# A change to a kernel

A Trainium2 kernel in raw Bass. Each change is traced through the code before it is run; then its result is given, and at the end why.

## The inputs

From the reference program:

~~~python
kernel_name = 'mk_adj_preln_d2_adj_r2_4b2689'
~~~

The reference program's inputs, by name, type and shape:

~~~text
x: float32 [4096, 128]
adj: float32 [4096, 4096]
L0_gnn_kernel: float32 [128, 128]
L0_gnn_bias: float32 [128]
L0_gnn_beta: float32 [4096]
L1_gnn_W_msg: float32 [128, 128]
L1_gnn_b_msg: float32 [128]
L1_gnn_W_q: float32 [128, 128]
L1_gnn_W_k: float32 [128, 128]
L1_gnn_gate_bias: float32 []
L1_gnn_W_upd: float32 [256, 128]
L1_gnn_b_upd: float32 [128]
L1_gnn_ln_gamma: float32 [128]
L1_gnn_ln_beta: float32 [128]
~~~

## The kernel

This version passes the check below. Parts that the changes do not touch are left out, as marked.

~~~python
import concourse.bass as bass
from concourse import mybir
from contextlib import ExitStack
P = 128
N = 4096
F = 128
CHUNKS = N // P
BLOCKS = 4
W = N // BLOCKS
HALF = 512
SUBS = HALF // P
PAIRS = CHUNKS // 2
RING = 4
GATE_RING = 4
# ... lines 15 to 35 stand in the diff
    ctx = ExitStack()
    with ctx:
        def sb(name, shape, dt=F32):
            return ctx.enter_context(nc.sbuf_tensor(name, shape, dt))
        def pb(name, shape):
            return ctx.enter_context(nc.psum_tensor(name, shape, F32))
        def sem(name):
            return ctx.enter_context(nc.semaphore(name))
        adj = sb("adj", [P, RING, 2, W])
# ... lines 45 to 55 stand in the diff
        msg_lo = sb("msg_lo", [P, CHUNKS, F], F32R)
        msgt_hi = sb("msgt_hi", [P, N], F32R)
        msgt_lo = sb("msgt_lo", [P, N], F32R)
        agg_sb = sb("agg_sb", [P, W])
# ... lines 60 to 65 stand in the diff
        BIAS0, B_UPD, GAMMA, BETA_LN = (rows_sb[:, k * F:(k + 1) * F] for k in range(4))
        GATE_BIAS = rows_sb[:, 4 * F:4 * F + 1]
        cols_sb = sb("cols_sb", [P, CHUNKS + 1])
        B_MSG = cols_sb[:, CHUNKS:CHUNKS + 1]
        g_hi = sb("g_hi", [P, F], F32R)
        g_lo = sb("g_lo", [P, F], F32R)
        ident = sb("ident", [P, P])
# ... lines 73 to 86 stand in the diff
        w_landed = sem("w_landed")
        rows_landed = sem("rows_landed")
        cols_landed = sem("cols_landed")
        adj_landed = [sem(f"adj_landed{r}") for r in range(RING)]
        consts_ready = sem("consts_ready")
# ... lines 92 to 95 left out
        eps_added = sem("eps_added")
        rstd_ready = sem("rstd_ready")
        shift_ready = sem("shift_ready")
        h_ready = sem("h_ready")
        h_hi_ready = sem("h_hi_ready")
        h_lo_ready = sem("h_lo_ready")
        bias_added = sem("bias_added")
        g_ready = sem("g_ready")
        g_hi_ready = sem("g_hi_ready")
        g_lo_ready = sem("g_lo_ready")
# ... lines 106 to 112 stand in the diff
        inv_ready = sem("inv_ready")
        x1_ready = sem("x1_ready")
        h2_ready = sem("h2_ready")
        h2_turned = sem("h2_turned")
        h2t_ready = sem("h2t_ready")
# ... lines 118 to 123 left out
        msg_split = sem("msg_split")
        q_ready = sem("q_ready")
        q_hi_ready = sem("q_hi_ready")
        q_lo_ready = sem("q_lo_ready")
        logit_ready = sem("logit_ready")
# ... lines 129 to 135 stand in the diff
        summed = sem("summed")
        frelu_ready = sem("frelu_ready")
        norm_ready = sem("norm_ready")
        scaled = sem("scaled")
        out_stored = sem("out_stored")
        N_GROUPS = CHUNKS // GROUP
        HALVES = 2 * BLOCKS
        def sub(ap, e):
            return ap[:, e * P:(e + 1) * P]
        def half(ap, k):
            return ap[:, k * HALF:(k + 1) * HALF]
        def h_split(c, part):
            return part[:, SPLIT0.index(c) * F:(SPLIT0.index(c) + 1) * F]
        def half_nodes(ap, b, hb):
            return ap[:, bass.ds(b * (W // P) + hb * SUBS, SUBS), :]
        def half_cols(ap, b, hb):
            return ap[:, bass.ds(b * W + hb * HALF, HALF)]
        def pair_of(c):
            return (c // 2) % RING
# ... lines 155 to 160 stand in the diff
            return b * CHUNKS + (c - back + 1)
        block = ctx.enter_context(nc.Block())
        @block.sync
        def _(sp):
            for g in range(N_GROUPS):
                sp.dma_start(x1[:, g * GROUP:(g + 1) * GROUP, :], x[g]).then_inc(x_landed[g], 16)
            def load(layer, b, p, first=False):
                done = b * CHUNKS + 2 * (p - RING) + 2
                if first and p < RING:
                    if layer == 1:
                        sp.wait_ge(adj_used, BLOCKS * CHUNKS + done)
                elif layer == 0:
                    sp.wait_ge(adj_used, done)
                else:
                    sp.wait_ge(gate_ready, done)
                src = adj_t[bass.ds(b, 1), p].rearrange("o p g i -> (o p) g i")
                sp.dma_start(adj[:, p % RING, :, :], src).then_inc(adj_landed[p % RING], 16)
            for p in range(PAIRS):
                load(0, 0, p, first=True)
            with sp.Fori(1, BLOCKS) as b:
                for p in range(PAIRS):
                    load(0, b, p)
            for p in range(PAIRS):
                load(1, 0, p, first=True)
# ... lines 185 to 196 stand in the diff
            sp.wait_ge(out_stored, 16 * HALVES)
        @block.tensor
        def _(pe):
            def split_products(dst, w_hi, w_lo, m_hi, m_lo, start, stop, before_lo=None):
                for k, (wt, mv) in enumerate([(w_hi, m_hi), (w_lo, m_hi), (w_hi, m_lo)]):
                    if k == 2 and before_lo is not None:
                        before_lo()
                    for hf in range(2):
                        mm = pe.matmul(half(dst, hf), wt, mv(hf), start=start and k == 0, stop=stop and k == 2)
                return mm
            pe.wait_ge(w_landed, 16)
            pe.matmul(SCR0[:, 0:F], WQ_T, WK_T, start=True, stop=True).then_inc(g_ready, 1)
            def tile0(b, c, first):
                if first and c % GROUP == 0:
                    pe.wait_ge(h_ready, c // GROUP + 1)
                    pe.wait_ge(h_lo_ready, c // GROUP + 1)
                start, stop = c == 0, c == CHUNKS - 1
                if c in NATIVE0:
                    pe.wait_ge(deg_added, b * (CHUNKS - 1) + max(c, 1))
                    for hf in range(2):
                        if start and not first:
                            pe.wait_ge(sum_copied, 2 * (b - 1) + hf + 1)
                        mm = pe.matmul(half(agg_ps, hf), h_f32[:, NATIVE0.index(c), :],
                                       half(adj[:, pair_of(c), c % 2, :], hf), start=start, stop=stop)
                else:
                    s = SPLIT0.index(c)
                    pe.wait_ge(adj_hi_ready, b * NSPLIT + s + 1)
# ... lines 224 to 235 stand in the diff
                        if not (isinstance(b, int) and b == 0 and hb == 0):
                            pe.wait_ge(msg_split, r)
                            pe.wait_ge(msgt_copied, 2 * r)
                        else:
                            pe.wait_ge(g_lo_ready, 1)
                        if hb == 0:
                            for e in range(W // P):
                                pe.matmul(SCR1[:, e:e + 1], sub(deg_block, e), ones[:, 0:1], start=True, stop=True)
# ... lines 244 to 261 stand in the diff
                            mm = pe.transpose(sub(SCR0, e), sub(msgt_f, e), ident[:, :])
                        mm.then_inc(msg_turned, 1)
            def query(b_next):
                for k, (wt, mv) in enumerate([(g_hi, msgt_hi), (g_lo, msgt_hi), (g_hi, msgt_lo)]):
                    for hf in range(2):
                        mm = pe.matmul(half(scr, hf), wt[:, :], half_cols(mv, b_next, hf), start=k == 0, stop=k == 2)
                mm.then_inc(q_ready, 1)
            def logits(b, c, first):
                if c == 0:
                    pe.wait_ge(q_lo_ready, b + 1)
                if first and c in (0, 24, 28):
                    pe.wait_ge(msgt_split, HALVES if c == 28 else HALVES - 1 if c == 24 else HALVES - 2)
                free = prev(b, c, 2, first)
                if free is not None:
                    pe.wait_ge(sig_ready, free)
                par = b % 2
                split_products(logit_ps[:, c % 2, :], sub(msgt_hi, c), sub(msgt_lo, c),
                               lambda hf: half_cols(hq_hi, par, hf),
                               lambda hf: half_cols(hq_lo, par, hf), True, True).then_inc(logit_ready, 1)
            def aggregate(b, c, first):
                t = b * CHUNKS + c
                if c == 0:
# ... lines 284 to 304 stand in the diff
            pe.wait_ge(ident_ready, 1)
# ... lines 306 to 319 stand in the diff
            with pe.Fori(1, BLOCKS) as b:
                for c in range(CHUNKS):
                    logits(b, c, False)
                    if c >= LAG:
                        aggregate(b, c - LAG, False)
                    else:
                        aggregate(b - 1, CHUNKS - LAG + c, False)
                    epilogue1(b - 1, c)
                    if c == SL_Q:
                        pe.wait_ge(summed, 2 * b)
# ... lines 330 to 343 stand in the diff
                    dst = (h_f32[:, NATIVE0.index(c), :] if c in NATIVE0
                           else u1[:, g * NS + SPLIT_IN_GROUP.index(k), :])
                    i = act.activation(dst, x1[:, c, :], ACT.Relu, bias=shift[:, k:k + 1], scale=rstd[:, k:k + 1])
                i.then_inc(h_ready, 1)
                act.wait_ge(h_ready, g + 1)
# ... lines 349 to 356 stand in the diff
                if not (first and s < SPLIT_RING):
                    before = SPLIT0[s - SPLIT_RING] if s >= SPLIT_RING else SPLIT0[s - SPLIT_RING] - CHUNKS
                    act.wait_ge(adj_used, b * CHUNKS + before + 1)
                act.activation(tile_hi[:, s % SPLIT_RING, :], adj[:, pair_of(c), c % 2, :],
                               ACT.Copy).then_inc(adj_hi_ready, 1)
            def copy_sums(done, count, halves=(0, 1)):
# ... lines 363 to 386 stand in the diff
            def q_hi(b_next):
                act.wait_ge(q_ready, b_next + 1)
                act.activation(hq_hi[:, bass.ds((b_next % 2) * W, W)], scr[:, :], ACT.Copy).then_inc(q_hi_ready, 1)
            def square(b, c):
                landed(act, 1, b, c)
                pair = adj[:, pair_of(c), :, :]
                act.activation(pair, pair, ACT.Square).then_inc(squared, 1)
            def sigmoid(b, c, first):
                act.wait_ge(logit_ready, b * CHUNKS + c + 1)
                free = prev(b, c, GATE_RING, first)
                if free is not None:
                    act.wait_ge(gate_lo_ready, free)
                if first and c == 3:
                    act.wait_ge(projected, HALVES - 1)
                act.activation(gate[:, c % GATE_RING, :], logit_ps[:, c % 2, :], ACT.Sigmoid,
                               bias=GATE_BIAS, scale=float(F) ** -0.5).then_inc(sig_ready, 1)
            def gate_hi(b, c, first):
                act.wait_ge(gate_ready, b * CHUNKS + c + 1)
                free = prev(b, c, SPLIT_RING, first)
# ... lines 406 to 445 stand in the diff
                for c in range(CHUNKS):
# ... lines 447 to 455 stand in the diff
                    if c % 2 == 0 and c + 2 < CHUNKS:
                        square(b, c + 2)
# ... lines 458 to 500 stand in the diff
            dve.wait_ge(ident_ready, 1)
            def add_degree(b, c):
                landed(dve, 0, b, c)
                here = adj[:, pair_of(c), c % 2, :]
                if c // (W // P) == b:
                    e = c % (W // P)
                    dve.scalar_tensor_tensor(out=sub(here, e), in0=ident[:, :], scalar=cols_sb[:, c:c + 1],
                                             in1=sub(here, e), op0=ALU.mult, op1=ALU.add).then_inc(diag_added, 1)
# ... lines 509 to 511 left out
                before = adj[:, pair_of(0), 0, :] if c == 1 else deg_sum
                if b or c > 1:
                    dve.wait_ge(deg_added, b * (CHUNKS - 1) + c - 1)
                dst = deg_sum if c < CHUNKS - 1 else deg_block
                if c == CHUNKS - 1 and b > 0:
                    dve.wait_ge(projected, 2 * b - 1)
                dve.tensor_tensor(dst, before, here, ALU.add).then_inc(deg_added, 1)
            def adj_lo(b, c):
# ... lines 520 to 536 stand in the diff
                                out=x1[:, c, :], in0=sub(SCR0, e), scalar=inv_deg[:, hb * SUBS + e:hb * SUBS + e + 1],
# ... lines 538 to 555 stand in the diff
            def q_lo(b_next):
                dve.wait_ge(q_hi_ready, b_next + 1)
                at = bass.ds((b_next % 2) * W, W)
                dve.tensor_tensor(hq_lo[:, at], scr[:, :], hq_hi[:, at].bitcast(F32),
                                  ALU.subtract).then_inc(q_lo_ready, 1)
            def gates(b, c):
                t = b * CHUNKS + c
                dve.wait_ge(squared, b * PAIRS + c // 2 + 1)
                dve.wait_ge(sig_ready, t + 1)
                g = gate[:, c % GATE_RING, :]
                dve.tensor_tensor(g, g, adj[:, pair_of(c), c % 2, :], ALU.mult).then_inc(gate_ready, 1)
            def stats_wait(b, slot):
# ... lines 568 to 609 stand in the diff
                for c in range(CHUNKS):
                    stats_wait(b - 1, c)
                    gates(b, c)
                    if c >= 1:
# ... lines 614 to 625 stand in the diff
            pool.wait_ge(ident_zeroed, 1)
# ... lines 627 to 658 stand in the diff
    import concourse.bacc as _bacc
    from concourse import mybir as _mybir
    from concourse.bass_utils import run_bass_kernel_spmd as _run
    a = _np.asarray
    groups = CHUNKS // GROUP
    arrays = {
        "in_x": a(x).reshape(groups, GROUP, P, F).transpose(0, 2, 1, 3),
        "in_adj_t": a(adj).reshape(BLOCKS, W, PAIRS, 2, P).transpose(0, 2, 4, 3, 1),
        "in_weights": _np.stack([a(L0_gnn_kernel), a(L1_gnn_W_msg), a(L1_gnn_W_upd)[:F], a(L1_gnn_W_upd)[F:],
# ... lines 668 to 674 left out
    args = [nc.dram_tensor(k, v.shape, _mybir.dt.from_np(v.dtype), kind="ExternalInput").ap()
            for k, v in arrays.items()]
    out = nc.dram_tensor("out_0", (2 * BLOCKS, P, HALF), _mybir.dt.float32, kind="ExternalOutput").ap()
    gnn_kernel(nc, *args, out)
    got = _run(nc, [arrays], core_ids=[0]).results[0]["out_0"]
    return got.reshape(2 * BLOCKS, P, SUBS, F).transpose(0, 2, 1, 3).reshape(N, F)
~~~

## The check

Each version is built for the chip and then run in the instruction-level simulator with its race detector on. The run must end, and the outputs must be finite and agree with the reference within bounds. A version can fail by a data race, a semaphore race, a deadlock, NaN or inf, wrong values, a read of memory that it has not written, or a refusal by the build. The simulator fills memory that was never written with NaN and refuses most reads of bytes that still belong to an earlier tile.

## Change 1, to the kernel above

~~~diff
--- before.py
+++ after.py
@@ -15,21 +15,36 @@
 SPLIT_RING = 2
 LAG = 2
 GROUP = 8
-SPLIT_IN_GROUP = [3, 6]
+LO_BY_POOL = [0, 2, 4, 5, 7]
+LO_BY_DVE = [3]
+SPLIT_IN_GROUP = sorted(LO_BY_POOL + LO_BY_DVE)
+HI_BY_DVE = [1, 4, 6]
 NATIVE_IN_GROUP = [k for k in range(GROUP) if k not in SPLIT_IN_GROUP]
 NS, NN = len(SPLIT_IN_GROUP), len(NATIVE_IN_GROUP)
 SPLIT0 = [c for c in range(CHUNKS) if c % GROUP in SPLIT_IN_GROUP]
 NATIVE0 = [c for c in range(CHUNKS) if c % GROUP in NATIVE_IN_GROUP]
 NSPLIT = len(SPLIT0)
+POOL0 = [c for c in SPLIT0 if c % GROUP in LO_BY_POOL]
+DVE0 = [c for c in SPLIT0 if c % GROUP in LO_BY_DVE]
+DVE1 = [c for c in range(CHUNKS) if c % GROUP in HI_BY_DVE]
+ACT1 = [c for c in range(CHUNKS) if c not in DVE1]
 LN_EPS = 1e-5
 F32 = mybir.dt.float32
 F32R = mybir.dt.float32r
 ALU = mybir.AluOpType
 ACT = mybir.ActivationFunctionType
-EPI_START = [1, 12]
-(SL_PROJECT, SL_RESIDUAL, SL_SHIFT, SL_RELU, SL_TURN, SL_TURNED, SL_MESSAGE, SL_MSG_COPY,
- SL_MSG_LO, SL_MSG_TURN, SL_M_HI, SL_M_LO) = 0, 1, 2, 3, 4, 5, 6, 7, 8, 8, 9, 10
+class Slots:
+    def __init__(self, start, project, residual, shift, relu, turn, turned, message, msg_copy, msg_lo,
+                 msg_turn, m_hi, m_lo):
+        self.start, self.project, self.residual, self.shift, self.relu = start, project, residual, shift, relu
+        self.turn, self.turned, self.message, self.msg_copy, self.msg_lo = turn, turned, message, msg_copy, msg_lo
+        self.msg_turn, self.m_hi, self.m_lo = msg_turn, m_hi, m_lo
+IN_LAYER0 = Slots([1, 15], project=0, residual=3, shift=5, relu=5, turn=4, turned=7, message=6, msg_copy=9,
+                  msg_lo=10, msg_turn=8, m_hi=11, m_lo=12)
+IN_LAYER1 = Slots([1, 12], project=0, residual=1, shift=2, relu=3, turn=4, turned=5, message=6, msg_copy=7,
+                  msg_lo=8, msg_turn=8, m_hi=9, m_lo=10)
 FIN_START = [2, 12]
+FIN_START_LAST = [0, 1]
 (SL_UPDATE, SL_SUM, SL_FRELU, SL_FSTATS, SL_FSHIFT, SL_FNORM) = 1, 2, 3, 4, 6, 7
 SL_Q, SL_Q_HI, SL_Q_LO = 24, 25, 26
 def gnn_kernel(nc, x, adj_t, weights, rows, cols, out):
@@ -45,11 +60,11 @@
         gate = sb("gate", [P, GATE_RING, W])
         tile_hi = sb("tile_hi", [P, SPLIT_RING, W], F32R)
         tile_lo = sb("tile_lo", [P, SPLIT_RING, W], F32R)
-        deg_sum = gate[:, 2, :]
         deg_block = gate[:, 3, :]
         h_f32 = sb("h_f32", [P, len(NATIVE0), F])
-        hq_hi = sb("hq_hi", [P, 2 * W], F32R)
-        hq_lo = sb("hq_lo", [P, 2 * W], F32R)
+        HQ = max(2 * W, NSPLIT * F)
+        hq_hi = sb("hq_hi", [P, HQ], F32R)
+        hq_lo = sb("hq_lo", [P, HQ], F32R)
         x1 = sb("x1", [P, CHUNKS, F])
         u1 = sb("u1", [P, CHUNKS, F])
         msg_hi = sb("msg_hi", [P, CHUNKS, F], F32R)
@@ -60,6 +75,9 @@
         node_a = sb("node_a", [P, SUBS, F])
         node_b = sb("node_b", [P, HALF])
         msgt_f = sb("msgt_f", [P, HALF])
+        node_c = sb("node_c", [P, HALF])
+        fin_rows = [node_a[:, :, :], msgt_f[:, :].rearrange("p (a f) -> p a f", a=SUBS)]
+        fin_out = [node_b[:, :], node_c[:, :]]
         w_sb = sb("w_sb", [P, 6, F])
         W0, WMSG, WU_H, WU_A, WQ_T, WK_T = (w_sb[:, k, :] for k in range(6))
         rows_sb = sb("rows_sb", [P, 4 * F + 1])
@@ -73,14 +91,22 @@
         ones = sb("ones", [P, 1])
         minus_half = sb("minus_half", [P, GROUP])
         eps = sb("eps", [P, GROUP])
-        stats = sb("stats", [P, GROUP, 6])
-        mean_var = sb("mean_var", [P, GROUP, 2])
-        var_eps = sb("var_eps", [P, GROUP])
-        rstd = sb("rstd", [P, GROUP])
-        shift = sb("shift", [P, GROUP])
+        stats_sb = sb("stats_sb", [P, 2 * SUBS, 6])
+        mean_var_sb = sb("mean_var_sb", [P, 2 * SUBS, 2])
+        ve_sb = sb("ve_sb", [P, 3, 2 * SUBS])
+        def ln_half(hb):
+            rows_h = slice(hb * SUBS, (hb + 1) * SUBS)
+            return (stats_sb[:, rows_h, :], mean_var_sb[:, rows_h, :], ve_sb[:, 0, rows_h], ve_sb[:, 1, rows_h],
+                    ve_sb[:, 2, rows_h])
+        def ln_group(g):
+            room = gate[:, 0, 11 * GROUP * g:11 * GROUP * (g + 1)]
+            return (room[:, 0:6 * GROUP].rearrange("p (k s) -> p k s", s=6),
+                    room[:, 6 * GROUP:8 * GROUP].rearrange("p (k s) -> p k s", s=2),
+                    room[:, 8 * GROUP:9 * GROUP], room[:, 9 * GROUP:10 * GROUP], room[:, 10 * GROUP:11 * GROUP])
         inv_deg = sb("inv_deg", [P, W // P])
         agg_ps = pb("agg_ps", [P, W])
         logit_ps = pb("logit_ps", [P, 2, W])
+        deg_sum = logit_ps[:, 1, :]
         scr = pb("scr", [P, W])
         SCR0, SCR1 = scr[:, 0:HALF], scr[:, HALF:W]
         x_landed = [sem(f"x_landed{g}") for g in range(CHUNKS // GROUP)]
@@ -106,7 +132,8 @@
         diag_added = sem("diag_added")
         deg_added = sem("deg_added")
         adj_hi_ready = sem("adj_hi_ready")
-        adj_lo_ready = sem("adj_lo_ready")
+        adj_lo_pool = sem("adj_lo_pool")
+        adj_lo_dve = sem("adj_lo_dve")
         adj_used = sem("adj_used")
         sum_copied = sem("sum_copied")
         projected = sem("projected")
@@ -129,7 +156,8 @@
         sig_ready = sem("sig_ready")
         squared = sem("squared")
         gate_ready = sem("gate_ready")
-        gate_hi_ready = sem("gate_hi_ready")
+        gate_hi_act = sem("gate_hi_act")
+        gate_hi_dve = sem("gate_hi_dve")
         gate_lo_ready = sem("gate_lo_ready")
         gate_used = sem("gate_used")
         updated = sem("updated")
@@ -155,6 +183,16 @@
         def landed(eng, layer, b, c):
             eng.wait_ge(adj_landed[pair_of(c)],
                         (b + layer * BLOCKS) * (16 * PAIRS // RING) + 16 * (c // 2 // RING + 1))
+        def wait_adj_lo(eng, b, c):
+            if c in POOL0:
+                eng.wait_ge(adj_lo_pool, b * len(POOL0) + POOL0.index(c) + 1)
+            else:
+                eng.wait_ge(adj_lo_dve, b * len(DVE0) + DVE0.index(c) + 1)
+        def wait_gate_hi(eng, b, c):
+            if c in ACT1:
+                eng.wait_ge(gate_hi_act, b * len(ACT1) + ACT1.index(c) + 1)
+            else:
+                eng.wait_ge(gate_hi_dve, b * len(DVE1) + DVE1.index(c) + 1)
         def prev(b, c, back, first):
             if first and c < back:
                 return None
@@ -185,12 +223,12 @@
             def store(b, hb):
                 sp.wait_ge(scaled, 3 * (2 * b + hb + 1))
                 dst = out[bass.ds(2 * b + hb, 1)].rearrange("o p n -> (o p) n")
-                sp.dma_start(dst, node_b[:, :]).then_inc(out_stored, 16)
+                sp.dma_start(dst, fin_out[hb]).then_inc(out_stored, 16)
             with sp.Fori(1, BLOCKS) as b:
                 for p in range(PAIRS):
                     load(1, b, p)
                     for hb in range(2):
-                        if p == (FIN_START[hb] + SL_FNORM) // 2 + RING:
+                        if p == (FIN_START[hb] + SL_FNORM + 3) // 2 + RING:
                             store(b - 1, hb)
             for hb in range(2):
                 store(BLOCKS - 1, hb)
@@ -224,12 +262,12 @@
                     mm = split_products(agg_ps, h_split(c, hq_hi), h_split(c, hq_lo),
                                         lambda hf: half(tile_hi[:, s % SPLIT_RING, :], hf),
                                         lambda hf: half(tile_lo[:, s % SPLIT_RING, :], hf), start, stop,
-                                        lambda: pe.wait_ge(adj_lo_ready, b * NSPLIT + s + 1))
+                                        lambda: wait_adj_lo(pe, b, c))
                 mm.then_inc(adj_used, 1)
-            def epilogue0(b, slot):
+            def epilogue0(b, slot, sl):
                 for hb in range(2):
-                    at, r = slot - EPI_START[hb], 2 * b + hb
-                    if at == SL_PROJECT:
+                    at, r = slot - sl.start[hb], 2 * b + hb
+                    if at == sl.project:
                         pe.wait_ge(sum_copied, 2 * b + 2)
                         if hb == 0:
                             pe.wait_ge(deg_added, (b + 1) * (CHUNKS - 1))
@@ -244,18 +282,18 @@
                         for e in range(SUBS):
                             mm = pe.matmul(sub(SCR0, e), sub(agg_sb, hb * SUBS + e), W0, start=True, stop=True)
                         mm.then_inc(projected, 1)
-                    if at == SL_TURN:
+                    if at == sl.turn:
                         pe.wait_ge(h2_ready, r + 1)
                         for e in range(SUBS):
                             mm = pe.transpose(sub(SCR0, e), node_a[:, e, :], ident[:, :])
                         mm.then_inc(h2_turned, 1)
-                    if at == SL_MESSAGE:
+                    if at == sl.message:
                         pe.wait_ge(h2t_ready, r + 1)
                         pe.matmul(SCR1, WMSG, node_b[:, :], start=True, stop=True).then_inc(msgt_ready, 1)
                         for e in range(SUBS):
                             mm = pe.matmul(sub(SCR0, e), sub(node_b, e), WU_H, start=True, stop=True)
                         mm.then_inc(msgt_ready, 1)
-                    if at == SL_MSG_TURN:
+                    if at == sl.msg_turn:
                         pe.wait_ge(u1_ready, r + 1)
                         pe.wait_ge(msgt_copied, 2 * (r + 1))
                         for e in range(SUBS):
@@ -284,21 +322,19 @@
                     pe.wait_ge(sum_copied, 2 * (BLOCKS + b))
                 if first and c in (0, 24, 28):
                     pe.wait_ge(msg_split, HALVES if c == 28 else HALVES - 1 if c == 24 else HALVES - 2)
-                pe.wait_ge(gate_hi_ready, t + 1)
+                wait_gate_hi(pe, b, c)
                 split_products(agg_ps, msg_hi[:, c, :], msg_lo[:, c, :],
                                lambda hf: half(tile_hi[:, c % SPLIT_RING, :], hf),
                                lambda hf: half(tile_lo[:, c % SPLIT_RING, :], hf), c == 0, c == CHUNKS - 1,
                                lambda: pe.wait_ge(gate_lo_ready, t + 1)).then_inc(gate_used, 1)
-            def epilogue1(b, slot):
+            def epilogue1(b, slot, start=FIN_START):
                 for hb in range(2):
-                    at, r = slot - FIN_START[hb], 2 * b + hb
+                    at, r = slot - start[hb], 2 * b + hb
                     if at == SL_UPDATE:
                         pe.wait_ge(sum_copied, 2 * (BLOCKS + b + 1))
                         pe.wait_ge(q_lo_ready, b + 2)
-                        if hb:
-                            pe.wait_ge(summed, r)
                         for e in range(SUBS):
-                            mm = pe.matmul(sub(SCR0, e), sub(agg_sb, hb * SUBS + e), WU_A, start=True, stop=True)
+                            mm = pe.matmul(sub(half(scr, hb), e), sub(agg_sb, hb * SUBS + e), WU_A, start=True, stop=True)
                         mm.then_inc(updated, 1)
             for c in range(CHUNKS):
                 tile0(0, c, True)
@@ -306,14 +342,14 @@
             with pe.Fori(1, BLOCKS) as b:
                 for c in range(CHUNKS):
                     tile0(b, c, False)
-                    epilogue0(b - 1, c)
+                    epilogue0(b - 1, c, IN_LAYER0)
             pe.wait_ge(msg_split, HALVES - 2)
             query(0)
             for c in range(CHUNKS):
                 logits(0, c, True)
                 if c >= LAG:
                     aggregate(0, c - LAG, True)
-                epilogue0(BLOCKS - 1, c)
+                epilogue0(BLOCKS - 1, c, IN_LAYER1)
                 if c == SL_Q:
                     pe.wait_ge(msg_split, HALVES)
                     query(1)
@@ -330,14 +366,15 @@
                         query((b + 1) % BLOCKS)
             for c in range(CHUNKS - LAG, CHUNKS):
                 aggregate(BLOCKS - 1, c, False)
-            for slot in range(CHUNKS):
-                epilogue1(BLOCKS - 1, slot)
+            for slot in range(SL_FNORM + 2):
+                epilogue1(BLOCKS - 1, slot, FIN_START_LAST)
         @block.scalar
         def _(act):
             act.dma_start(rows_sb[:, :], rows.partition_broadcast(P)).then_inc(rows_landed, 16)
             act.dma_start(cols_sb[:, :], cols).then_inc(cols_landed, 16)
             act.dma_start(w_sb[:, :, :], weights).then_inc(w_landed, 16)
-            for g in range(N_GROUPS):
+            def h_group(g):
+                _, _, _, rstd, shift = ln_group(g)
                 act.wait_ge(shift_ready, g + 1)
                 for k in range(GROUP):
                     c = g * GROUP + k
@@ -349,8 +386,6 @@
                 act.activation(hq_hi[:, g * NS * F:(g + 1) * NS * F],
                                u1[:, g * NS:(g + 1) * NS, :].rearrange("p a f -> p (a f)"),
                                ACT.Copy).then_inc(h_hi_ready, 1)
-            act.wait_ge(g_ready, 1)
-            act.activation(g_hi[:, :], SCR0[:, 0:F], ACT.Copy).then_inc(g_hi_ready, 1)
             def adj_hi(b, c, first):
                 s = SPLIT0.index(c)
                 act.wait_ge(deg_added, b * (CHUNKS - 1) + c)
@@ -363,24 +398,25 @@
                 act.wait_ge(done, count)
                 for hf in halves:
                     act.activation(half(agg_sb, hf), half(agg_ps, hf), ACT.Copy).then_inc(sum_copied, 1)
-            def epilogue0(b, slot):
+            def epilogue0(b, slot, sl):
                 for hb in range(2):
-                    at, r = slot - EPI_START[hb], 2 * b + hb
-                    if at == SL_RELU:
+                    at, r = slot - sl.start[hb], 2 * b + hb
+                    if at == sl.relu:
                         act.wait_ge(shift_ready, N_GROUPS + r + 1)
+                        _, _, _, rstd, shift = ln_half(hb)
                         for e in range(SUBS):
                             i = act.activation(node_a[:, e, :], x1[:, bass.ds(b * (W // P) + hb * SUBS + e, 1), :],
                                                ACT.Relu, bias=shift[:, e:e + 1], scale=rstd[:, e:e + 1])
                         i.then_inc(h2_ready, 1)
-                    if at == SL_TURNED:
+                    if at == sl.turned:
                         act.wait_ge(h2_turned, r + 1)
                         act.activation(node_b[:, :], SCR0, ACT.Copy).then_inc(h2t_ready, 1)
-                    if at == SL_MSG_COPY:
+                    if at == sl.msg_copy:
                         act.wait_ge(msgt_ready, 2 * r + 1)
                         act.activation(msgt_f[:, :], SCR1, ACT.Identity, bias=B_MSG).then_inc(msgt_copied, 1)
                         act.activation(half_cols(msgt_hi, b, hb), SCR1, ACT.Identity,
                                        bias=B_MSG).then_inc(msgt_copied, 1)
-                    if at == SL_M_HI:
+                    if at == sl.m_hi:
                         act.wait_ge(msg_turned, r + 1)
                         act.activation(half_nodes(msg_hi, b, hb),
                                        SCR0.rearrange("p (a f) -> p a f", a=SUBS), ACT.Copy).then_inc(msg_hi_ready, 1)
@@ -406,40 +442,46 @@
                 if free is not None:
                     act.wait_ge(gate_used, free)
                 act.activation(tile_hi[:, c % SPLIT_RING, :], gate[:, c % GATE_RING, :],
-                               ACT.Copy).then_inc(gate_hi_ready, 1)
-            def epilogue1(b, slot):
+                               ACT.Copy).then_inc(gate_hi_act, 1)
+            def epilogue1(b, slot, start=FIN_START):
                 for hb in range(2):
-                    at, r = slot - FIN_START[hb], 2 * b + hb
+                    at, r = slot - start[hb], 2 * b + hb
                     if at == SL_FRELU:
                         act.wait_ge(summed, r + 1)
-                        act.activation(node_a[:, :, :], node_a[:, :, :], ACT.Relu).then_inc(frelu_ready, 1)
+                        act.activation(fin_rows[hb], fin_rows[hb], ACT.Relu).then_inc(frelu_ready, 1)
                     if at == SL_FNORM:
                         act.wait_ge(shift_ready, N_GROUPS + HALVES + r + 1)
-                        if not (isinstance(b, int) and b == 0 and hb == 0):
-                            act.wait_ge(out_stored, 16 * r)
+                        _, _, _, rstd, shift = ln_half(hb)
                         for e in range(SUBS):
-                            i = act.activation(sub(node_b, e), node_a[:, e, :], ACT.Identity,
+                            i = act.activation(sub(fin_out[hb], e), fin_rows[hb][:, e, :], ACT.Identity,
                                                bias=shift[:, e:e + 1], scale=rstd[:, e:e + 1])
                         i.then_inc(norm_ready, 1)
-            for c in SPLIT0:
-                adj_hi(0, c, True)
+            h_group(0)
+            act.wait_ge(g_ready, 1)
+            act.activation(g_hi[:, :], SCR0[:, 0:F], ACT.Copy).then_inc(g_hi_ready, 1)
+            for c in range(CHUNKS):
+                if c % GROUP == 0 and c // GROUP + 1 < N_GROUPS:
+                    h_group(c // GROUP + 1)
+                if c in SPLIT0:
+                    adj_hi(0, c, True)
             with act.Fori(1, BLOCKS) as b:
-                copy_sums(adj_used, b * CHUNKS)
                 for c in range(CHUNKS):
                     if c in SPLIT0:
                         adj_hi(b, c, False)
-                    epilogue0(b - 1, c)
+                    if c == 0:
+                        copy_sums(adj_used, b * CHUNKS)
+                    epilogue0(b - 1, c, IN_LAYER0)
             copy_sums(adj_used, BLOCKS * CHUNKS)
             act.wait_ge(rows_landed, 16)
             q_hi(0)
             square(0, 0)
             for c in range(CHUNKS):
                 sigmoid(0, c, True)
-                if c >= 1:
+                if c - 1 in ACT1:
                     gate_hi(0, c - 1, True)
                 if c % 2 == 0 and c + 2 < CHUNKS:
                     square(0, c + 2)
-                epilogue0(BLOCKS - 1, c)
+                epilogue0(BLOCKS - 1, c, IN_LAYER1)
                 if c == SL_Q_HI:
                     q_hi(1)
             with act.Fori(1, BLOCKS) as b:
@@ -447,9 +489,9 @@
                     if c == 0:
                         square(b, 0)
                     sigmoid(b, c, False)
-                    if c >= 1:
+                    if c - 1 in ACT1:
                         gate_hi(b, c - 1, False)
-                    else:
+                    if c == 0 and CHUNKS - 1 in ACT1:
                         gate_hi(b - 1, CHUNKS - 1, False)
                     if c == LAG - 1:
                         copy_sums(gate_used, b * CHUNKS)
@@ -458,43 +500,49 @@
                     epilogue1(b - 1, c)
                     if c == SL_Q_HI:
                         q_hi(b + 1)
-            gate_hi(BLOCKS - 1, CHUNKS - 1, False)
+            if CHUNKS - 1 in ACT1:
+                gate_hi(BLOCKS - 1, CHUNKS - 1, False)
             copy_sums(gate_used, BLOCKS * CHUNKS)
-            for slot in range(CHUNKS):
-                epilogue1(BLOCKS - 1, slot)
+            for slot in range(SL_FNORM + 2):
+                epilogue1(BLOCKS - 1, slot, FIN_START_LAST)
         @block.vector
         def _(dve):
             dve.memset(ones[:, :], 1.0).then_inc(consts_ready, 1)
             dve.memset(minus_half[:, :], -0.5).then_inc(consts_ready, 1)
             dve.memset(eps[:, :], LN_EPS).then_inc(consts_ready, 1)
-            def partial_stats(parts):
+            def partial_stats(parts, ln):
                 for k, part in enumerate(parts):
-                    i = dve.bn_stats(stats[:, k, :], part)
+                    i = dve.bn_stats(ln[0][:, k, :], part)
                 i.then_inc(bn_done, 1)
-            def whole_stats(rows_n):
+            def whole_stats(rows_n, ln):
                 for k in range(rows_n):
-                    i = dve.bn_aggr(mean_var[:, k, :], stats[:, k, :])
+                    i = dve.bn_aggr(ln[1][:, k, :], ln[0][:, k, :])
                 i.then_inc(stats_ready, 1)
-            def layer_stats(parts, n):
-                partial_stats(parts)
+            def layer_stats(parts, n, ln):
+                partial_stats(parts, ln)
                 dve.wait_ge(bn_done, n + 1)
-                whole_stats(len(parts))
-            def layer_shift(rows_n, n):
+                whole_stats(len(parts), ln)
+            def layer_shift(n, ln):
                 dve.wait_ge(rstd_ready, n + 1)
-                dve.scalar_tensor_tensor(out=shift[:, 0:rows_n], in0=mean_var[:, 0:rows_n, 0], scalar=-1.0,
-                                         in1=rstd[:, 0:rows_n], op0=ALU.mult, op1=ALU.mult).then_inc(shift_ready, 1)
-            for g in range(N_GROUPS):
+                dve.scalar_tensor_tensor(out=ln[4], in0=ln[1][:, :, 0], scalar=-1.0,
+                                         in1=ln[3], op0=ALU.mult, op1=ALU.mult).then_inc(shift_ready, 1)
+            def x_stats(g):
                 dve.wait_ge(x_landed[g], 16)
-                if g:
-                    dve.wait_ge(shift_ready, g)
-                layer_stats([x1[:, g * GROUP + k, :] for k in range(GROUP)], g)
-                if g:
-                    dve.wait_ge(h_ready, g)
-                layer_shift(GROUP, g)
+                layer_stats([x1[:, g * GROUP + k, :] for k in range(GROUP)], g, ln_group(g))
+            def h_lo(g):
                 dve.wait_ge(h_hi_ready, g + 1)
                 cols_g = slice(g * NS * F, (g + 1) * NS * F)
                 dve.tensor_tensor(hq_lo[:, cols_g], u1[:, g * NS:(g + 1) * NS, :].rearrange("p a f -> p (a f)"),
                                   hq_hi[:, cols_g].bitcast(F32), ALU.subtract).then_inc(h_lo_ready, 1)
+            x_stats(0)
+            x_stats(1)
+            layer_shift(0, ln_group(0))
+            x_stats(2)
+            layer_shift(1, ln_group(1))
+            x_stats(3)
+            layer_shift(2, ln_group(2))
+            layer_shift(3, ln_group(3))
+            h_lo(0)
             dve.wait_ge(g_hi_ready, 1)
             dve.tensor_tensor(g_lo[:, :], SCR0[:, 0:F], g_hi[:, :].bitcast(F32), ALU.subtract).then_inc(g_lo_ready, 1)
             dve.wait_ge(cols_landed, 16)
@@ -520,17 +568,17 @@
                 s = SPLIT0.index(c)
                 dve.wait_ge(adj_hi_ready, b * NSPLIT + s + 1)
                 dve.tensor_tensor(tile_lo[:, s % SPLIT_RING, :], adj[:, pair_of(c), c % 2, :],
-                                  tile_hi[:, s % SPLIT_RING, :].bitcast(F32), ALU.subtract).then_inc(adj_lo_ready, 1)
-            def epilogue0(b, slot):
+                                  tile_hi[:, s % SPLIT_RING, :].bitcast(F32), ALU.subtract).then_inc(adj_lo_dve, 1)
+            def epilogue0(b, slot, sl):
                 for hb in range(2):
-                    at, r = slot - EPI_START[hb], 2 * b + hb
-                    if at == SL_RESIDUAL:
+                    at, r = slot - sl.start[hb], 2 * b + hb
+                    if at == sl.residual:
                         dve.wait_ge(projected, r + 1)
                         if hb == 0:
                             dve.reciprocal(inv_deg[:, :], SCR1[:, 0:W // P]).then_inc(inv_ready, 1)
                             dve.wait_ge(inv_ready, b + 1)
                             if b == 0:
-                                dve.wait_ge(bias_added, 1)
+                                dve.wait_ge(bias_added, N_GROUPS)
                         for e in range(SUBS):
                             c = b * (W // P) + hb * SUBS + e
                             i = dve.scalar_tensor_tensor(
@@ -538,18 +586,19 @@
                                 in1=x1[:, c, :], op0=ALU.mult, op1=ALU.add)
                         i.then_inc(x1_ready, 1)
                         dve.wait_ge(x1_ready, r + 1)
-                        layer_stats([x1[:, b * (W // P) + hb * SUBS + e, :] for e in range(SUBS)], N_GROUPS + r)
-                    if at == SL_SHIFT:
-                        layer_shift(SUBS, N_GROUPS + r)
-                    if at == SL_MSG_COPY:
+                        layer_stats([x1[:, b * (W // P) + hb * SUBS + e, :] for e in range(SUBS)], N_GROUPS + r,
+                                    ln_half(hb))
+                    if at == sl.shift:
+                        layer_shift(N_GROUPS + r, ln_half(hb))
+                    if at == sl.msg_copy:
                         dve.wait_ge(msgt_ready, 2 * r + 2)
                         dve.tensor_tensor(half_nodes(u1, b, hb), SCR0.rearrange("p (a f) -> p a f", a=SUBS),
                                           B_UPD.unsqueeze(1).broadcast_to([P, SUBS, F]), ALU.add).then_inc(u1_ready, 1)
-                    if at == SL_MSG_LO:
+                    if at == sl.msg_lo:
                         dve.wait_ge(msgt_copied, 2 * (r + 1))
                         dve.tensor_tensor(half_cols(msgt_lo, b, hb), msgt_f[:, :],
                                           half_cols(msgt_hi, b, hb).bitcast(F32), ALU.subtract).then_inc(msgt_split, 1)
-                    if at == SL_M_LO:
+                    if at == sl.m_lo:
                         dve.wait_ge(msg_hi_ready, r + 1)
                         dve.tensor_tensor(half_nodes(msg_lo, b, hb), SCR0.rearrange("p (a f) -> p a f", a=SUBS),
                                           half_nodes(msg_hi, b, hb).bitcast(F32), ALU.subtract).then_inc(msg_split, 1)
@@ -568,42 +617,50 @@
                 for hb in range(2):
                     if slot == FIN_START[hb] + SL_FSTATS + 1:
                         dve.wait_ge(bn_done, N_GROUPS + HALVES + 2 * b + hb + 1)
+            def gate_hi(b, c, first):
+                dve.wait_ge(gate_ready, b * CHUNKS + c + 1)
+                free = prev(b, c, SPLIT_RING, first)
+                if free is not None:
+                    dve.wait_ge(gate_used, free)
+                dve.tensor_copy(tile_hi[:, c % SPLIT_RING, :], gate[:, c % GATE_RING, :]).then_inc(gate_hi_dve, 1)
             def gate_lo(b, c):
-                dve.wait_ge(gate_hi_ready, b * CHUNKS + c + 1)
+                wait_gate_hi(dve, b, c)
                 dve.tensor_tensor(tile_lo[:, c % SPLIT_RING, :], gate[:, c % GATE_RING, :],
                                   tile_hi[:, c % SPLIT_RING, :].bitcast(F32), ALU.subtract).then_inc(gate_lo_ready, 1)
-            def epilogue1(b, slot):
+            def epilogue1(b, slot, start=FIN_START):
                 for hb in range(2):
-                    at, r = slot - FIN_START[hb], 2 * b + hb
+                    at, r = slot - start[hb], 2 * b + hb
                     if at == SL_SUM:
                         dve.wait_ge(updated, r + 1)
-                        if not (isinstance(b, int) and b == 0 and hb == 0):
-                            dve.wait_ge(norm_ready, r)
-                        dve.tensor_tensor(node_a[:, :, :], SCR0.rearrange("p (a f) -> p a f", a=SUBS),
+                        dve.tensor_tensor(fin_rows[hb], half(scr, hb).rearrange("p (a f) -> p a f", a=SUBS),
                                           half_nodes(u1, b, hb), ALU.add).then_inc(summed, 1)
                     if at == SL_FSTATS:
                         dve.wait_ge(frelu_ready, r + 1)
-                        partial_stats([node_a[:, e, :] for e in range(SUBS)])
+                        partial_stats([fin_rows[hb][:, e, :] for e in range(SUBS)], ln_half(hb))
                         if isinstance(b, int):
                             dve.wait_ge(bn_done, N_GROUPS + HALVES + r + 1)
-                            whole_stats(SUBS)
+                            whole_stats(SUBS, ln_half(hb))
                     if at == SL_FSTATS + 1 and not isinstance(b, int):
-                        whole_stats(SUBS)
+                        whole_stats(SUBS, ln_half(hb))
                     if at == SL_FSHIFT:
-                        layer_shift(SUBS, N_GROUPS + HALVES + r)
+                        layer_shift(N_GROUPS + HALVES + r, ln_half(hb))
             for b in range(BLOCKS):
                 for c in range(CHUNKS):
+                    if b == 0 and c % GROUP == SUBS and c // GROUP + 1 < N_GROUPS:
+                        h_lo(c // GROUP + 1)
                     add_degree(b, c)
-                    if c - 1 in SPLIT0:
+                    if c - 1 in DVE0:
                         adj_lo(b, c - 1)
                     if b:
-                        epilogue0(b - 1, c)
+                        epilogue0(b - 1, c, IN_LAYER0)
             q_lo(0)
             for c in range(CHUNKS):
                 gates(0, c)
                 if c >= 1:
                     gate_lo(0, c - 1)
-                epilogue0(BLOCKS - 1, c)
+                if c in DVE1:
+                    gate_hi(0, c, True)
+                epilogue0(BLOCKS - 1, c, IN_LAYER1)
                 if c == SL_Q_LO:
                     q_lo(1)
             with dve.Fori(1, BLOCKS) as b:
@@ -614,12 +671,14 @@
                         gate_lo(b, c - 1)
                     else:
                         gate_lo(b - 1, CHUNKS - 1)
+                    if c in DVE1:
+                        gate_hi(b, c, False)
                     epilogue1(b - 1, c)
                     if c == SL_Q_LO:
                         q_lo(b + 1)
             gate_lo(BLOCKS - 1, CHUNKS - 1)
-            for slot in range(CHUNKS):
-                epilogue1(BLOCKS - 1, slot)
+            for slot in range(SL_FNORM + 2):
+                epilogue1(BLOCKS - 1, slot, FIN_START_LAST)
         @block.gpsimd
         def _(pool):
             pool.memset(ident[:, :], 0.0).then_inc(ident_zeroed, 1)
@@ -627,32 +686,51 @@
             pool.affine_select(out=ident[:, :], in_=ident[:, :], compare_op=ALU.not_equal, fill=1.0, base=0,
                                pattern=[[-1, P]], channel_multiplier=1).then_inc(ident_ready, 1)
             pool.wait_ge(consts_ready, 3)
-            def inv_std(rows_n, n):
+            def inv_std(n, ln):
+                rows_n = ln[2].shape[1]
                 pool.wait_ge(stats_ready, n + 1)
-                pool.tensor_tensor(var_eps[:, 0:rows_n], mean_var[:, 0:rows_n, 1], eps[:, 0:rows_n],
-                                   ALU.add).then_inc(eps_added, 1)
+                pool.tensor_tensor(ln[2], ln[1][:, :, 1], eps[:, 0:rows_n], ALU.add).then_inc(eps_added, 1)
                 pool.wait_ge(eps_added, n + 1)
-                pool.tensor_tensor(rstd[:, 0:rows_n], var_eps[:, 0:rows_n], minus_half[:, 0:rows_n],
-                                   ALU.pow).then_inc(rstd_ready, 1)
+                pool.tensor_tensor(ln[3], ln[2], minus_half[:, 0:rows_n], ALU.pow).then_inc(rstd_ready, 1)
+            def adj_lo(b, c):
+                s = SPLIT0.index(c)
+                pool.wait_ge(adj_hi_ready, b * NSPLIT + s + 1)
+                pool.tensor_tensor(tile_lo[:, s % SPLIT_RING, :], adj[:, pair_of(c), c % 2, :],
+                                   tile_hi[:, s % SPLIT_RING, :].bitcast(F32), ALU.subtract).then_inc(adj_lo_pool, 1)
             for g in range(N_GROUPS):
-                if g:
-                    pool.wait_ge(h_ready, g)
-                inv_std(GROUP, g)
-            pool.wait_ge(rows_landed, 16)
-            pool.wait_ge(h_ready, N_GROUPS)
-            pool.tensor_tensor(x1[:, :, :], x1[:, :, :], BIAS0.unsqueeze(1).broadcast_to([P, CHUNKS, F]),
-                               ALU.add).then_inc(bias_added, 1)
-            with pool.Fori(0, HALVES) as r:
-                inv_std(SUBS, N_GROUPS + r)
-            with pool.Fori(0, HALVES) as r:
-                inv_std(SUBS, N_GROUPS + HALVES + r)
-                y = node_b[:, :].rearrange("p (a f) -> p a f", a=SUBS)
-                pool.wait_ge(norm_ready, r + 1)
-                pool.tensor_tensor(y, y, GAMMA.unsqueeze(1).broadcast_to([P, SUBS, F]), ALU.mult).then_inc(scaled, 1)
-                pool.wait_ge(scaled, 3 * r + 1)
-                pool.tensor_tensor(y, y, BETA_LN.unsqueeze(1).broadcast_to([P, SUBS, F]), ALU.add).then_inc(scaled, 1)
-                pool.wait_ge(scaled, 3 * r + 2)
-                pool.tensor_tensor(y, y, x1[:, bass.ds(r * SUBS, SUBS), :], ALU.add).then_inc(scaled, 1)
+                inv_std(g, ln_group(g))
+            for c in range(CHUNKS):
+                if c in POOL0:
+                    adj_lo(0, c)
+                if c % GROUP == GROUP - 1:
+                    g = c // GROUP
+                    pool.wait_ge(rows_landed, 16)
+                    pool.wait_ge(h_ready, g + 1)
+                    here = x1[:, g * GROUP:(g + 1) * GROUP, :]
+                    pool.tensor_tensor(here, here, BIAS0.unsqueeze(1).broadcast_to([P, GROUP, F]),
+                                       ALU.add).then_inc(bias_added, 1)
+            with pool.Fori(1, BLOCKS) as b:
+                for c in range(CHUNKS):
+                    if c in POOL0:
+                        adj_lo(b, c)
+                    for hb in range(2):
+                        if c == IN_LAYER0.start[hb] + IN_LAYER0.residual:
+                            inv_std(N_GROUPS + 2 * (b - 1) + hb, ln_half(hb))
+            for hb in range(2):
+                inv_std(N_GROUPS + 2 * (BLOCKS - 1) + hb, ln_half(hb))
+            def output_step(step, y, other, r):
+                pool.tensor_tensor(y, y, other, [ALU.mult, ALU.add, ALU.add][step]).then_inc(scaled, 1)
+                if step < 2:
+                    pool.wait_ge(scaled, 3 * r + step + 1)
+            with pool.Fori(0, BLOCKS) as b:
+                for hb in range(2):
+                    r = 2 * b + hb
+                    inv_std(N_GROUPS + HALVES + r, ln_half(hb))
+                    y = fin_out[hb].rearrange("p (a f) -> p a f", a=SUBS)
+                    pool.wait_ge(norm_ready, r + 1)
+                    output_step(0, y, GAMMA.unsqueeze(1).broadcast_to([P, SUBS, F]), r)
+                    output_step(1, y, BETA_LN.unsqueeze(1).broadcast_to([P, SUBS, F]), r)
+                    output_step(2, y, half_nodes(x1, b, hb), r)
 def kernel(x, adj, L0_gnn_kernel, L0_gnn_bias, L0_gnn_beta, L1_gnn_W_msg, L1_gnn_b_msg, L1_gnn_W_q, L1_gnn_W_k,
            L1_gnn_gate_bias, L1_gnn_W_upd, L1_gnn_b_upd, L1_gnn_ln_gamma, L1_gnn_ln_beta):
     import numpy as _np
~~~

### Trace

1. The hunks, in order.
- Constants: `SPLIT_IN_GROUP` becomes [0,2,3,4,5,7]. Hence NS=6, `NATIVE_IN_GROUP`=[1,6], NSPLIT=24, `POOL0` has 20 chunks, `DVE0` 4, `DVE1` 12, `ACT1` 20. Slot tables become objects.
- Buffers: `deg_sum` moves from gate slot 2 to `logit_ps[:, 1, :]`. `hq_hi`/`hq_lo` grow to 3072 columns. `node_c`, `fin_rows` and `fin_out` are new. Statistics are split per half (`ln_half`) and per group (`ln_group`, in gate slot 0).
- Semaphores: `adj_lo_pool`/`adj_lo_dve` and `gate_hi_act`/`gate_hi_dve`, with two wait helpers.
- SP: stores read `fin_out[hb]`.
- PE: `wait_adj_lo`, `wait_gate_hi`, slot arguments, and the update goes to `half(scr, hb)`.
- ACT: `h_group` is interleaved with `adj_hi`, and `copy_sums` moves behind `adj_hi(b, 0)`.
- DVE: reordered statistics, `h_lo` interleaved, some `gate_hi` work.
- Pool: low parts of the adjacency, bias per group, epilogue work in loops over b.

2. Space. Bytes per partition: adj 32768, gate 16384, tiles 16384, h_f32 4096, hq 24576, x1+u1 32768, four msg buffers 65536, agg_sb 4096, node_a/node_b/msgt_f/node_c 8192, w_sb 3072, rows_sb 2052, cols_sb 132, g_hi/g_lo 1024, ident 512, ones/minus_half/eps 68, stats 192+64+96, inv_deg 32. The total is 212044. The Trainium skill's SBUF page gives about 208 KiB usable, about 212,800 bytes, so a little under 800 bytes remain. Padding of a few odd-sized tensors stays below 100 bytes. PSUM is 2+4+2 = 8 banks, unchanged.

3. `deg_sum` in PSUM. The DVE add has `before` = deg_sum (PSUM) and `here` in SBUF, so only one tensor input comes from PSUM, with an fp32 output. Does PE's first write of `logit_ps[:, 1]` wait for the last read? The last layer 0 chunk, c=31 (31%8=7), is split. ACT waits `deg_added` >= 3*31+31 = 124 before its `adj_hi_ready` increment, and PE waits for that increment. Ordered.

4. `ln_group(3)` ends at column 352 of gate slot 0, inside 1024. The first sigmoid into slot 0 is on ACT in layer 1, after every `h_group`. The last Pool and DVE accesses to the room precede `shift_ready`, which ACT waited for. Closed.

5. Chunk 0 is now a split chunk; formerly the lowest was 3. What does `adj_hi(0, 0, True)` wait for? Its lines are `s = SPLIT0.index(c)`, `act.wait_ge(deg_added, b * (CHUNKS - 1) + c)`, then the `adj_used` wait under `if not (first and s < SPLIT_RING)`, then the activation reading `adj[:, pair_of(c), c % 2, :]`. With b=0, c=0 the first wait is `deg_added` >= 0, which is always true. s=0 skips the second. No `landed(act, 0, ...)` call stands there.

6. Does an earlier ACT wait supply the order? Before it ACT runs `h_group(0)` (shift_ready 1, h_ready), `g_ready` 1, and `h_group(1)` (shift_ready 2). `g_ready` follows `w_landed`. `shift_ready` follows `x_landed[0..1]` and Pool's powers. The adjacency arrives through `adj_landed[0]`, which none of these chains touches. DVE first waits on it in `add_degree(0, 0)`, issued after `layer_shift(3, ...)`, `h_lo(0)`, and the `g_lo`, cols and ident waits. The x loads being issued earlier on SP gives no order either: the Trainium skill's DMA page says two DMAs are not ordered by sharing a queue or engine, and only the completion semaphore orders them. So ACT reads ring slot 0 beside the DMA that writes it.

7. The diagonal makes a second conflict on the same bytes. For b=0, c=0, `c // (W // P) == b` holds, so DVE writes `sub(here, 0)`, bytes 0 to 511 of chunk 0, incrementing `diag_added`. ACT waits for neither `diag_added` nor a positive `deg_added`. At c=2 the wait is `deg_added` >= 2, which lies behind DVE's landed wait for that chunk. So c=2 closes and the fault is confined to c=0. The omitted lines 509 to 511 are on DVE and cannot turn a wait for 0 into an ordering one.

8. Middle trip, b=1, c=0: `deg_added` >= 31 means block 0's adds are finished. s=0 gives `before` = SPLIT0[-2] - 32 = 29-32 = -3 and `adj_used` >= 32-3+1 = 30. Pair 0 of block 1 is loaded by SP after `adj_used` >= 32+2*(0-4)+2 = 26. Neither bound shows that load has landed, so the race recurs in each block. b=3 is the same with 93.

9. PE side of chunk 0. The native branch has `if start and not first: pe.wait_ge(sum_copied, ...)`. The split branch has only `adj_hi_ready` (line 223), directly followed by `mm = split_products(agg_ps, ...)`. For b=1, c=0 PE waits `adj_hi_ready` >= 25 and writes agg_ps with start=True. ACT now issues `adj_hi(b, 0, False)` first and `copy_sums(adj_used, b * CHUNKS)` afterwards, so the increment to 25 does not cover the copies. PE overwrites agg_ps while ACT has yet to read block 0's sums. The Trainium skill's PSUM page says a TensorE write and a ScalarE read of one bank and quadrant together collide. This is a second race, later than step 5.

10. Remaining places. `wait_adj_lo` counts: b=1, c=3 gives `adj_lo_dve` >= 5, matching DVE's one increment per entry of `DVE0`. `wait_gate_hi` for c=1 gives `gate_hi_dve` >= 1, set by DVE's `gate_hi(0, 1)`. Bias is now four increments, and DVE waits for `N_GROUPS`=4. The final update writes separate halves of scr, and `half_nodes(x1, b, hb)` matches the former `r * SUBS` rows. The new Pool operands (adj, tiles, node buffers, gate room) are all SBUF. No deadlock appears in the early loops: Pool's `adj_lo(0, c)` needs only `adj_hi_ready`.

11. Weighing. The unordered read of adj chunk 0 by ACT, against its load and DVE's diagonal write, is met first and needs no particular schedule to be unordered. If the load is late, the same read could surface as unwritten or NaN memory. The agg_ps overwrite comes one block later. The forecast is a data race.

Verdict before the run: it fails with a data race (chance of passing: 4 in 100).

### Result

The version failed with a data race.

~~~text
RaceCondition: Single-core race (core 0)
READ(adj) without proper synchronization with prior op WRITE(adj) that updates adj_landed0 to 16, but this READ only waited on adj_landed0 >= 0. The prior op is SDMA packets on HWDGE queue of SP (qSPDynamicHW) engines 0,1,2,3,4,5,6,7,8,9,10,11,12,13,14,15 (#4 on engine 0).
Prior Instruction I-56 :  SP DMACopy out=[dt.float32@adj_set:[[8192, 128], [1, 2048]]] in=[dt.float32@in_adj_t_set:[[2048, 128], [1, 2048]]] queue=qSPDynamicHW mode=Copy oob_is_err=True cce_op=AluOpType.bypass single_packet=False ant_dge_precooked=True  update:S[adj_landed0]+=16
Current Instruction I-2353 : ACT Activation wait:S[deg_added]>=0 out=[dt.float32r@tile_hi_set:[[2048, 128], [1, 1024]]] in=[dt.float32@adj_set:[[8192, 128], [1, 1024]], 0, 1, 0] func=ActivationFunctionType.Copy  update:S[adj_hi_ready]++1
~~~

## Trying a fix

Step 5 found this fault: I-2353 is `adj_hi(0, 0, True)`, its `deg_added` >= 0 is empty, and I-56 is the chunk's load with `adj_landed0` at 16. Step 9's `agg_ps` overwrite and the last `node_c` rewrite, unordered against store 5, are mended too.

~~~diff
--- before.py
+++ after.py
@@ -260,4 +260,6 @@
                     s = SPLIT0.index(c)
                     pe.wait_ge(adj_hi_ready, b * NSPLIT + s + 1)
+                    if start and not first:
+                        pe.wait_ge(sum_copied, 2 * b)
                     mm = split_products(agg_ps, h_split(c, hq_hi), h_split(c, hq_lo),
                                         lambda hf: half(tile_hi[:, s % SPLIT_RING, :], hf),
@@ -389,5 +391,5 @@
             def adj_hi(b, c, first):
                 s = SPLIT0.index(c)
-                act.wait_ge(deg_added, b * (CHUNKS - 1) + c)
+                act.wait_ge(deg_added, b * (CHUNKS - 1) + max(c, 1))
                 if not (first and s < SPLIT_RING):
                     before = SPLIT0[s - SPLIT_RING] if s >= SPLIT_RING else SPLIT0[s - SPLIT_RING] - CHUNKS
@@ -504,4 +506,5 @@
                 gate_hi(BLOCKS - 1, CHUNKS - 1, False)
             copy_sums(gate_used, BLOCKS * CHUNKS)
+            act.wait_ge(out_stored, 16 * (HALVES - 2))
             for slot in range(SL_FNORM + 2):
                 epilogue1(BLOCKS - 1, slot, FIN_START_LAST)
~~~

`deg_added` >= 31b+1 follows both landed waits and chunk 0's diagonal write, and DVE reaches that add without ACT's split. `sum_copied` >= 2b follows both copies of block b-1. `out_stored` >= 96 counts stores 0 to 5, while stores 6 and 7 need later ACT work. No wait closes a cycle. The main risk is the earlier reuse of `fin_out`, ordered only through later loads on the store's rings, or another hidden fault. Chance of passing: 77 in 100.

The patched version passed the check.

The pass confirms that the reported race is gone; the patched version was not run on a chip. It cures the fault and keeps the new split set and both output buffers. It gives up overlap: ACT starts chunk 0's high part only after DVE's add for chunk 1, and the last epilogue waits for stores 0 to 5. Neither the `sum_copied` hunk nor the `out_stored` hunk was tested alone, so neither is proven by the run. That `deg_added` >= 1 follows chunk 0's diagonal write in block 0 rests on both being compute instructions of DVE, with the increment on the later one.

## Why change 1 failed

The deciding rule is in the code and message: a read needs a wait reached from the load's completion, and a wait for 0 is reached from nothing.

Before the change the lowest split chunk was 3, and `deg_added` >= 3 lies behind DVE's `landed` waits. A chip could convert stale or partly loaded bytes, so it can be harmed too (not run).

The trace in hindsight. The forecast was right. Step 5 decided it, with the wait for 0, and step 6 showed that no earlier ACT wait covers the load.

The first result settles the load race in block 0 alone. The diagonal conflict of step 7, the later blocks of step 8 and the `agg_ps` overwrite of step 9 were not reached. The patched version closes them all: `max(c, 1)` makes every block's chunk 0 wait for DVE's add of chunk 1, and PE's split branch now waits for `sum_copied`.

Step 10 missed that the change drops `act.wait_ge(out_stored, 16 * r)`. Inside the loop a later load on the same rings, whose landing ACT waits for, comes after the store's read. No load follows store 5, so the last rewrite of `node_c` had no such order. The patched version waits there for 16 * (HALVES - 2) = 96. No run reported this conflict.

To carry over. When a change widens the set of chunks that go through a path, evaluate each wait of that path at the new lowest index: a count that comes to 0 orders nothing, a count that the previous block already reaches does not order this block's load, and a guard held only by the other branch is lost.
